# A change to a kernel

A Trainium2 kernel in raw Bass. Each change is traced through the code before it is run; then its result is given, and at the end why.

## The inputs

The reference program's inputs, by name, type and shape:

~~~text
x: float32 [12500, 32]
src: int32 [400000]
dst: int32 [400000]
edge_attr_10: float32 [400000, 10]
edge_attr_3: float32 [400000, 3]
edge_attr_32: float32 [400000, 32]
edge_weight: float32 [400000]
L1_gnn_u: float32 [1, 4]
L1_gnn_m1_g1: float32 [64]
L1_gnn_m1_b1: float32 [64]
L1_gnn_m1_w1: float32 [64, 64]
L1_gnn_m1_c1: float32 [64]
L1_gnn_m1_g2: float32 [64]
L1_gnn_m1_b2: float32 [64]
L1_gnn_m1_w2: float32 [64, 64]
L1_gnn_m1_c2: float32 [64]
L1_gnn_m1_g3: float32 [64]
L1_gnn_m1_b3: float32 [64]
L1_gnn_m1_w3: float32 [64, 64]
L1_gnn_m1_c3: float32 [64]
L1_gnn_m2_g1: float32 [96]
L1_gnn_m2_b1: float32 [96]
L1_gnn_m2_w1: float32 [96, 96]
L1_gnn_m2_c1: float32 [96]
L1_gnn_m2_g2: float32 [96]
L1_gnn_m2_b2: float32 [96]
L1_gnn_m2_w2: float32 [96, 96]
L1_gnn_m2_c2: float32 [96]
L1_gnn_m2_g3: float32 [96]
L1_gnn_m2_b3: float32 [96]
L1_gnn_m2_w3: float32 [96, 32]
L1_gnn_m2_c3: float32 [32]
L2_gnn_w: float32 [4, 32, 32]
L2_gnn_fc_w: float32 [1, 64]
L2_gnn_fc_b: float32 [1]
L2_gnn_bias: float32 [32]
L3_gnn_fc1_w1: float32 [10, 16]
L3_gnn_fc1_w2: float32 [16, 512]
L3_gnn_fc2_w1: float32 [10, 16]
L3_gnn_fc2_w2: float32 [16, 384]
~~~

## The kernel

This version passes the check below. Parts that the changes do not touch are left out, as marked.

~~~python
from contextlib import ExitStack
import numpy as np
import concourse.bass as bass
from concourse import mybir
P = 128
T = 5
SLOTS = 5
N, E, F = 12500, 400000, 32
NB = -(-N // P)
NP = NB * P
GROUPS = E // (P * T)
ITERS = GROUPS // SLOTS
COLS = E // P
GC = GROUPS // SLOTS
C2 = 2 * F
# ... lines 16 to 20 left out
I32 = mybir.dt.int32
# ... lines 22 to 24 left out
STRIPS = 3
VT = 294
VR = VT * P
SCAN = VT // STRIPS
LONG = STRIPS * P
assert VR >= NP + E // SPAN and SCAN * STRIPS == VT and SCAN <= P
ONE, FULL = 1, 16
# ... lines 32 to 46 left out
def cut(ap, **sizes):
    return ap.rearrange("p (t w) -> p t w", **sizes)
# ... lines 49 to 53 left out
    for turn in range(1, turns + 1):
# ... lines 55 to 81 left out
    first = nc.s_assert_within(word & 255, 0, HALF_WINDOWS - 1, skip_runtime_bounds_check_because="a half window's number")
# ... lines 83 to 86 left out
    first, n, further = half_window_of(nc, dve, m, s, g)
    before = further + g
# ... lines 89 to 96 left out
def sums_done(nc, dve, m, s, last="added"):
    _, n, further = half_window_of(nc, dve, m, s, GROUPS - 1)
    before = further + GROUPS - 1
    dve.wait_ge(s[last], ONE + before + n)
def split_visits_dve(nc, dve, m, s, g, acc):
    first, n, further = half_window_of(nc, dve, m, s, g)
    before = further + g
# ... lines 104 to 117 left out
    before = further + g
# ... lines 119 to 129 left out
def halves_sp(sp, m, s, width):
    odd, to = m["acc"], m["acc_moved"]
# ... lines 132 to 139 left out
def in_turn(eng, ahead, behind, peeled=0, iters=ITERS):
    def turn(i, last):
        for j in range(SLOTS):
            if not (last and j == SLOTS - 1):
                ahead(i + (j + 1) // SLOTS, (j + 1) % SLOTS)
            behind(i, j)
# ... lines 146 to 151 left out
def key_row_of(m, g, rows="key_rows"):
# ... lines 153 to 232 left out
def turn_keys_act(nc, act, m, s, cols):
    whole_tiles, banks = full_rows(cols)
    for k in range(banks):
        act.wait_ge(s["turned"], ONE + k + 1)
        whole = min(4 * P, max(whole_tiles - 4 * k, 0) * P)
        to = m["rows_turned"][:, 4 * P * k:4 * P * (k + 1)]
# ... lines 239 to 284 left out
def stage_setup(nc, m, s):
    with nc.Block() as block:
# ... lines 287 to 312 left out
        def _(dve):
# ... lines 314 to 318 left out
            nc.vector.tensor_scalar(m["ident"][:, :], m["ramp"][:, :], m["part"][:, :], None, ALU.is_equal)
            nc.vector.tensor_scalar(m["before"][:, :], m["ramp"][:, :], m["part"][:, :], None, ALU.is_gt)
# ... lines 321 to 327 left out
            with dve.Fori(0, ITERS) as i:
                for j in range(SLOTS):
                    dve.wait_ge(s["counted"][j], ONE + i)
# ... lines 331 to 342 left out
        def _(pe):
# ... lines 344 to 349 left out
            with pe.Fori(0, ITERS) as i:
                for j in range(SLOTS):
                    pe.wait_ge(s["hot"], ONE + SLOTS * i + j + 1)
                    pe.sem_inc(s["going"], 1)
# ... lines 354 to 357 left out
                    mm.then_inc(s["counted"][j], 1)
# ... lines 359 to 369 left out
class Ranks:
    def __init__(self, nc, m, s, stage, look_bank, ramp):
        self.nc, self.m, self.s, self.per, self.first = nc, m, s, RANKED[stage], RANKED_FROM[stage]
# ... lines 373 to 377 left out
    def load_sp(self, sp, i, n):
# ... lines 379 to 382 left out
        sp.dma_start(m["src_row"][n][:, :], m["src_rows"][bass.ds(g, 1), :].broadcast_to([P, T * P])).then_inc(s["src_row_in"][n], 16)
    def hot_dve(self, dve, i, n):
# ... lines 385 to 389 left out
        dve.wait_ge(s["src_row_in"][n], 16 * (i + 1))
# ... lines 391 to 396 left out
    def turn_pe(self, pe, i, n):
# ... lines 398 to 401 left out
        pe.sem_inc(s["going"], 1)
# ... lines 403 to 406 left out
    def low_act(self, act, i, n):
# ... lines 408 to 413 left out
        nc.scalar.copy(m["counts"][:, :], m["ps"][COUNT_BANK][:, 0:T * NB]).then_inc(s["rank_low"], 1)
    def look_pe(self, pe, i, n):
# ... lines 416 to 420 left out
        pe.sem_inc(s["going"], 1)
# ... lines 422 to 436 left out
    def place_dve(self, dve, i, n):
        nc, m, s = self.nc, self.m, self.s
        dve.wait_ge(s["rank_picked"], ONE + self.at(i, n) + 1)
        with nc.allow_low_precision(reason="one term of each sum is a whole number below 2 ** 24, the others are zero"):
            nc.vector.tensor_reduce(m["places"][:, self.cols(i, n)], cut(m["picked"][:, :], t=T), AX.X, ALU.add).then_inc(s["rank_placed"], 1)
RANK_SEMS = "rank_hot rank_split rank_low rank_turned rank_looked rank_picked rank_placed"
def stage_convolve(nc, m, s):
# ... lines 444 to 446 left out
    def hidden_pe(pe, i, j):
        pe.wait_ge(s["emb_in"][j], 16 * QUARTERS * (i + 1))
        pe.wait_ge(s["bent"], ONE + SLOTS * i + j)
        pe.sem_inc(s["going"], 1)
# ... lines 451 to 461 left out
    with nc.Block() as block:
        @block.vector
        def _(dve):
# ... lines 465 to 504 left out
            dve.wait_ge(s["stored"], 16)
# ... lines 506 to 514 left out
        def _(act):
# ... lines 516 to 521 left out
            for turn in (2, 3):
                act.wait_ge(s["to_root"], ONE + turn)
                nc.scalar.activation(m["root"][:, :], m["root"][:, :], ACT.Sqrt).then_inc(s["rooted"], 1)
# ... lines 525 to 527 left out
        def _(pe):
# ... lines 529 to 531 left out
            with pe.Fori(0, ITERS) as i:
                for j in range(SLOTS):
# ... lines 534 to 538 left out
                    pe.wait_ge(s["gathered"][j], 16 * T * (i + 1))
                    visits_pe(nc, pe, m, s, SLOTS * i + j, j, m["rows"][j][:, :].rearrange("p (t w) -> p t w", w=SPLIT)[:, :, 0:PIECES * WIDE], PIECES * WIDE)
        @block.sync
        def _(sp):
# ... lines 543 to 546 left out
            sp.dma_start(m["split_table"].rearrange("(b p) w -> p b w", p=P),
                         m["x_split"][:, :].rearrange("p (b w) -> p b w", w=SPLIT)).then_inc(s["stored"], 16)
            def load(i, j):
                g = SLOTS * i + j
                sp.wait_ge(s["used"][j], ONE + i)
                sp.dma_start(m["index"][j][:, :], m["src"][:, bass.ds(g * T, T)]).then_inc(s["indexed"][j], 16)
# ... lines 553 to 578 left out
            sp.wait_ge(s["stored"], 16)
# ... lines 580 to 583 left out
        def _(pool):
            pool.wait_ge(s["stored"], 16)
            with pool.Fori(0, ITERS) as i:
                for j in range(SLOTS):
                    pool.wait_ge(s["indexed"][j], 16 * (i + 1))
                    pool.wait_ge(s["used"][j], ONE + i)
                    pool.sem_inc(s["going"], 1)
                    for t in range(T):
# ... lines 592 to 594 left out
                        ).then_inc(s["gathered"][j], 16)
H = 64
W96 = F + H
CHUNK = 500
NCHUNKS = N // CHUNK
SLOPE = 0.1
def norm_columns(nc, dve, link, s, turn, c, count, gain, shift_in, d):
# ... lines 602 to 608 left out
    reciprocal_root(nc, dve, link, s, turn, var)
# ... lines 610 to 612 left out
def stage_bases(nc, m, s):
# ... lines 614 to 616 left out
    with nc.Block() as block:
        @block.vector
        def _(dve):
            link = Chain(dve, s["step"])
# ... lines 621 to 632 left out
            to, at = far, near
            while d < NB:
                link(nc.vector.tensor_copy(to[:, 0:d], at[:, 0:d]))
                link(nc.vector.tensor_tensor(to[:, d:NB], at[:, d:NB], at[:, 0:NB - d], ALU.add))
                to, at = at, to
                d *= 2
            link(nc.vector.tensor_tensor(at, at, total, ALU.subtract))
            link(nc.vector.tensor_tensor(at, at, m["ps"][0][:, 0:NB], ALU.add))
            link(nc.vector.tensor_copy(m["row_base"][:, :], at))
            link(nc.vector.tensor_scalar(base[:, 0, :], at, float(SPAN), None, ALU.mult))
            for t in range(1, T):
                link(nc.vector.tensor_tensor(base[:, t, :], base[:, t - 1, :], lanes[:, t - 1, :], ALU.add))
        @block.tensor
        def _(pe):
# ... lines 647 to 652 stand in the diff
    product = lambda: m["banks"][0:H, 4 * 512:4 * 512 + T * P]
    ranks = Ranks(nc, m, s, 1, 7, lambda n: m["ramp"][:, 0:n])
    with nc.Block() as block:
        @block.sync
        def _(sp):
            sp.dma_start(m["x_table"].rearrange("(b p) f -> p b f", p=P), x).then_inc(s["stored"], 16)
            for k, name in enumerate(("m1_w1", "m1_c1", "m1_g1", "m1_b1")):
                sp.dma_start(m["sb_" + name][:, :], m[name]).then_inc(s["weights"], 16)
            def load(i, j):
# ... lines 662 to 669 stand in the diff
                ranks.load_sp(sp, 0, n)
            with sp.Fori(1, ITERS) as i:
                for j in range(SLOTS):
                    load(i, j)
                    if j % 2 and j // 2 < ranks.per:
                        ranks.load_sp(sp, i, j // 2)
            sp.wait_ge(s["stored"], 16)
        @block.gpsimd
        def _(pool):
            pool.wait_ge(s["stored"], 16)
            with pool.Fori(0, ITERS) as i:
                for j in range(SLOTS):
                    pool.wait_ge(s["indexed"][j], 16 * (i + 1))
                    pool.wait_ge(s["turned"][j], ONE + i)
                    pool.sem_inc(s["going"], 1)
                    for t in range(T):
                        nc.gpsimd.indirect_dma_start(
                            out=m["rows"][j][:, t * C2:t * C2 + F], out_offset=None, in_=m["x_table"],
                            in_offset=bass.IndirectOffsetOnAxis(ap=m["index"][j][:, t:t + 1], axis=0),
                        ).then_inc(s["gathered"][j], 16)
        @block.vector
        def _(dve):
            link = Chain(dve, s["step"])
            link(nc.vector.tensor_tensor(tmp, x, rep(m["out_deg"][:, :], 2, F), ALU.mult))
            link(nc.vector.tensor_reduce(m["sums"][:, 0:F], m["tmp"][:, :].rearrange("p (b f) -> p f b", f=F), AX.X, ALU.add))
            link(nc.vector.tensor_tensor(tmp, tmp, x, ALU.mult))
            nc.vector.tensor_reduce(m["sums"][:, F:C2], m["tmp"][:, :].rearrange("p (b f) -> p f b", f=F), AX.X,
                                    ALU.add).then_inc(s["node_sums"], 1)
            dve.wait_ge(s["totals"], ONE + 1)
            for k in range(2):
                row = m["total_row"][0:1, k * C2:(k + 1) * C2]
                nc.vector.tensor_copy(row[:, 0:F], m["ps"][0][0:1, k * F:(k + 1) * F])
                ins = nc.vector.tensor_copy(row[:, F:C2], m["attr_sum"][0:1, k * F:(k + 1) * F])
            ins.then_inc(s["rowed"], 1)
            dve.wait_ge(s["columns"], ONE + 1)
            link(nc.vector.tensor_copy(m["bn"][0:C2, 0:2], m["ps"][0][0:C2, 0:2]))
            dve.wait_ge(s["weights"], 64)
            norm_columns(nc, dve, link, s, 1, m["bn"], E, m["sb_m1_g1"][:, :], m["sb_m1_b1"][:, :], C2)
            nc.vector.tensor_scalar(m["w"][0:C2, 0:H], m["sb_m1_w1"][:, :], m["bn"][0:C2, 2:3], None, ALU.mult).then_inc(s["folded"], 1)
            dve.wait_ge(s["shifted"], ONE + 1)
            link(nc.vector.tensor_tensor(m["bias"][0:H, 0:1], m["sb_m1_c1"][:, :], m["ps"][0][0:H, 0:1], ALU.add))
            nc.vector.tensor_scalar(m["bias"][0:H, 1:2], m["bias"][0:H, 0:1], SLOPE, None, ALU.mult).then_inc(s["biased"], 1)
            def flip(i, j):
                k = j % 2
                dve.wait_ge(s["turned"][j], ONE + i + 1)
                dve.wait_ge(s["multiplied"], ONE + (SLOTS * i + max(j - 1, 0)))
                nc.vector.tensor_copy(m["flipped"][k][:, 0:512], m["ps"][0][0:C2, :])
                nc.vector.tensor_copy(m["flipped"][k][:, 512:], m["ps"][1][0:C2, 0:P]).then_inc(s["flipped"], 1)
            def bend(i, j):
# ... lines 719 to 721 left out
                dve.wait_ge(s["lifted"], ONE + g + 1)
                dve.wait_ge(s["a1_out"][j], FULL + 16 * i)
                a1 = m["a1"][j]
                nc.vector.scalar_tensor_tensor(a1[:, :], product(), m["bias"][0:H, 0:1], m["lift"][j % 2][:, :], ALU.add, ALU.max
                                               ).then_inc(s["a1_made"], 1)
                if j >= SLOTS - ranks.per:
                    ranks.place_dve(dve, i, j - (SLOTS - ranks.per))
                dve.wait_ge(s["a1_made"], ONE + g + 1)
                nc.vector.bn_stats(m["stats"][:, bass.ds(g * 12, 6)], a1[:, 0:512])
                nc.vector.bn_stats(m["stats"][:, bass.ds(g * 12 + 6, 6)], a1[:, 512:]).then_inc(s["counted"], 1)
                if j < ranks.per:
                    ranks.hot_dve(dve, i, j)
            in_turn(dve, flip, bend, peeled=1)
            dve.wait_ge(s["counted"], ONE + GROUPS)
            nc.vector.bn_aggr(m["a1_stats"][0:H, 0:2], m["stats"][:, :])
# ... lines 737 to 744 stand in the diff
                    nc.scalar.activation(m["lift"][j % 2][:, :], product(), ACT.Identity, bias=m["bias"][0:H, 1:2],
                                         scale=SLOPE).then_inc(s["lifted"], 1)
                    act.wait_ge(s["a1_made"], ONE + g + 1)
# ... lines 748 to 753 stand in the diff
        def _(pe):
            pe.wait_ge(s["node_sums"], ONE + 1)
            nc.tensor.matmul(m["ps"][0][:, 0:C2], m["ones"][:, :], m["sums"][:, :], start=True, stop=True).then_inc(s["totals"], 1)
            pe.wait_ge(s["rowed"], ONE + 1)
            for k in range(2):
                mm = nc.tensor.matmul(m["ps"][0][0:C2, k:k + 1], m["total_row"][0:1, k * C2:(k + 1) * C2], m["ones"][0:1, 0:1],
                                      start=True, stop=True)
            mm.then_inc(s["columns"], 1)
            pe.wait_ge(s["folded"], ONE + 1)
            nc.tensor.matmul(m["ps"][0][0:H, 0:1], m["sb_m1_w1"][:, :], m["bn"][0:C2, 3:4], start=True, stop=True).then_inc(s["shifted"], 1)
# ... lines 764 to 770 stand in the diff
                    to = m["ps"][t // 4][0:C2, (t % 4) * P:(t % 4 + 1) * P]
                    mm = nc.tensor.transpose(to, m["rows"][j][:, t * C2:(t + 1) * C2], m["ident"][:, :])
                mm.then_inc(s["turned"][j], 1)
            def multiply(i, j):
                g = SLOTS * i + j
                pe.wait_ge(s["flipped"], ONE + g + 1)
                pe.wait_ge(s["a1_made"], ONE + g)
                pe.sem_inc(s["going"], 1)
                flipped = m["flipped"][j % 2]
                nc.tensor.matmul(m["ps"][4][0:H, :], m["w"][0:C2, 0:H], flipped[:, 0:512], start=True, stop=True)
                nc.tensor.matmul(m["ps"][5][0:H, 0:P], m["w"][0:C2, 0:H], flipped[:, 512:],
                                 start=True, stop=True).then_inc(s["multiplied"], 1)
                if 1 <= j < 1 + ranks.per:
                    ranks.turn_pe(pe, i, j - 1)
                if 2 <= j < 2 + ranks.per:
                    ranks.look_pe(pe, i, j - 2)
            in_turn(pe, turn, multiply, peeled=1)
# ... lines 788 to 800 left out
def marks_pool(nc, pool, m, s):
# ... lines 802 to 805 left out
    for b in range(NB):
        nc.gpsimd.indirect_dma_start(
            out=m["mark_dram"], out_offset=bass.IndirectOffsetOnAxis(ap=m["row_base"][:, b:b + 1], axis=0),
# ... lines 809 to 811 left out
def stage_edges_second(nc, m, s):
    W = H + 1
    with nc.Block() as block:
        @block.sync
        def _(sp):
            for name in ("m1_w2", "m1_g2", "m1_b2"):
                sp.dma_start(m["sb_" + name][:, :], m[name]).then_inc(s["weights"], 16)
            sp.dma_start(m["sb_m1_c2"][:, :], m["m1_c2"].broadcast_to([P, H])).then_inc(s["weights"], 16)
            sp.dma_start(m["keys"][:, :], m["keys_dram"]).then_inc(s["weights"], 16)
# ... lines 821 to 824 left out
        def _(act):
# ... lines 826 to 829 left out
            def lift(i, j):
# ... lines 831 to 833 left out
                nc.scalar.activation(m["lift2"][:, :], m["ps"][j % 2][:, 0:T * H], ACT.Copy, scale=SLOPE).then_inc(s["lifted"], 1)
            def square(i, j, again):
# ... lines 836 to 840 left out
                nc.scalar.square(cut(m["ps"][5][:, 0:T * H], t=T), cut(m["rows"][j][:, 0:T * W], t=T)[:, :, 0:H]).then_inc(s["squared"], 1)
# ... lines 842 to 854 left out
        def _(dve):
# ... lines 856 to 868 left out
            dve.wait_ge(s["weights"], 80)
            norm_columns(nc, dve, link, s, 1, m["a1_stats"], None, m["sb_m1_g2"][:, :], m["sb_m1_b2"][:, :], H)
            link(nc.vector.tensor_scalar(m["w"][0:H, 0:H], m["sb_m1_w2"][:, :], m["a1_stats"][0:H, 2:3], None, ALU.mult))
            nc.vector.tensor_copy(m["wide_shift"][0:H, :], m["a1_stats"][0:H, 3:4].broadcast_to([H, P])).then_inc(s["folded"], 1)
            dve.wait_ge(s["shifted"], ONE + 1)
            link(nc.vector.tensor_tensor(m["w"][H:H + 1, 0:H], m["sb_m1_c2"][H:H + 1, :], m["ps"][0][H:H + 1, 0:H], ALU.add))
            nc.vector.nop().then_inc(s["biased"], 1)
            def ahead(i, j):
                g = SLOTS * i + j
                first_hot(nc, m, g, j).then_inc(s["first_hot"], 1)
                dve.wait_ge(s["lifted"], ONE + g + 1)
                nc.vector.tensor_tensor(cut(m["rows"][j][:, 0:T * W], t=T)[:, :, 0:H], cut(m["ps"][j % 2][:, 0:T * H], t=T),
                                        cut(m["lift2"][:, :], t=T), ALU.max).then_inc(s["a2_made"], 1)
# ... lines 882 to 894 left out
        def _(pe):
            pe.wait_ge(s["folded"], ONE + 1)
            nc.tensor.matmul(m["ps"][0][:, 0:H], m["wide_shift"][0:H, :], m["sb_m1_w2"][:, :], start=True, stop=True).then_inc(s["shifted"], 1)
            pe.wait_ge(s["biased"], ONE + 1)
# ... lines 899 to 921 left out
def stage_nodes(nc, m, s):
    W = H + 1
    SW = SLAB * P
    with nc.Block() as block:
        @block.sync
        def _(sp):
            for name in m["node_weights"]:
                sp.dma_start(m["sb_" + name][:, :], m[name]).then_inc(s["weights"], 16)
            sp.wait_ge(s["cleared"], ONE + 1)
            sp.dma_start(m["c3_row"][H:H + 1, :], m["m1_c3"]).then_inc(s["weights"], 16)
        @block.scalar
        def _(act):
            roots_act(nc, act, s, 1, m["bn3"][0:H, 1:2])
            with act.Fori(0, SLABS) as i:
                act.wait_ge(s["turned"], ONE + i)
                nc.scalar.copy(m["acc_slab"][:, :], m["acc"][:, bass.ds(i * SLAB * W, SLAB * W)])
                nc.scalar.copy(m["x_slab"][:, :], m["x"][:, bass.ds(i * SLAB * F, SLAB * F)]).then_inc(s["slab"], 1)
            roots = [m["bn_agg"][0:H, 1:2], m["bn_x"][0:F, 1:2], m["bn_h"][0:W96, 1:2], m["bn_h"][0:W96, 1:2]]
            for layer in range(3):
                for turn in ((2, 3), (4,), (5,))[layer]:
                    act.wait_ge(s["to_root"], ONE + turn)
                    nc.scalar.activation(roots[turn - 2], roots[turn - 2], ACT.Sqrt).then_inc(s["rooted"], 1)
                act.wait_ge(s["biased"], ONE + layer + 1)
                with act.Fori(0, NCHUNKS) as c:
                    act.wait_ge(s["product"], ONE + layer * NCHUNKS + c + 1)
                    if layer < 2:
                        act.wait_ge(s["bent"], ONE + layer * NCHUNKS + c)
                        nc.scalar.activation(m["node_lift"][:, :], m["ps"][0][0:W96, 0:CHUNK], ACT.Identity,
                                             bias=m["bias96"][0:W96, :]).then_inc(s["lifted"], 1)
                    else:
                        nc.scalar.activation(m["x_turned"][:, bass.ds(c * CHUNK, CHUNK)], m["ps"][0][0:F, 0:CHUNK],
                                             ACT.Identity, bias=m["bias96"][0:F, :]).then_inc(s["lifted"], 1)
            act.wait_ge(s["lifted"], ONE + 3 * NCHUNKS)
            with act.Fori(0, SLABS) as i:
                act.wait_ge(s["turned_back"], ONE + i)
                nc.scalar.copy(m["out_slab"][:, :], m["x_turned"][:, bass.ds(i * SW, SW)]).then_inc(s["slab"], 1)
            act.wait_ge(s["to_root"], ONE + 6)
            nc.scalar.activation(m["root"][:, :], m["root"][:, :], ACT.Sqrt).then_inc(s["rooted"], 1)
        @block.vector
        def _(dve):
# ... lines 962 to 965 left out
            dve.wait_ge(s["totals"], ONE + 1)
            link(nc.vector.tensor_copy(m["bn3"][0:H, 0:1], m["ps"][0][0:H, 0:1]))
            link(nc.vector.tensor_copy(m["bn3"][0:H, 1:2], m["square_sum"][0:H, :]))
            dve.wait_ge(s["weights"], 16 * (len(m["node_weights"]) + 1))
# ... lines 970 to 972 left out
            nc.vector.nop().then_inc(s["folded"], 1)
            dve.wait_ge(s["w3_made"], ONE + 1)
            nc.vector.tensor_tensor(m["w3"][0:W, :], m["ps"][0][0:W, 0:H], m["c3_row"][0:W, :], ALU.add).then_inc(s["w3_out"], 1)
            with dve.Fori(0, SLABS) as i:
                dve.wait_ge(s["turned"], ONE + i + 1)
# ... lines 978 to 981 left out
                nc.vector.tensor_copy(m["x_turned"][:, bass.ds(i * SW + 512, SW - 512)], m["ps"][3][0:F, 0:SW - 512]
                                      ).then_inc(s["flipped"], 1)
# ... lines 984 to 999 left out
            nc.vector.nop().then_inc(s["folded"], 1)
            for layer in range(3):
                wide = W96 if layer < 2 else F
                dve.wait_ge(s["shifted"], ONE + layer + 1)
                c_in = (m["sb_m2_c1"], m["sb_m2_c2"], m["sb_m2_c3"])[layer]
                nc.vector.tensor_tensor(m["bias96"][0:wide, :], m["ps"][6][0:wide, 0:1], c_in[:, :], ALU.add).then_inc(s["biased"], 1)
                if layer == 2:
                    break
                with dve.Fori(0, NCHUNKS) as c:
                    n = layer * NCHUNKS + c
                    dve.wait_ge(s["lifted"], ONE + n + 1)
# ... lines 1011 to 1020 left out
                nc.vector.nop().then_inc(s["folded"], 1)
# ... lines 1022 to 1029 left out
        def _(pe):
            pe.wait_ge(s["summed"], ONE + 1)
            nc.tensor.matmul(m["ps"][0][0:H, 0:1], m["sums"][:, 0:H], m["ones"][:, 0:1], start=True, stop=True).then_inc(s["totals"], 1)
            pe.wait_ge(s["folded"], ONE + 1)
            nc.tensor.matmul(m["ps"][0][0:W, 0:H], m["fold3"][:, :], m["sb_m1_w3"][:, :], start=True, stop=True).then_inc(s["w3_made"], 1)
            pe.wait_ge(s["w3_out"], ONE + 1)
            with pe.Fori(0, SLABS) as i:
                pe.wait_ge(s["slab"], ONE + i + 1)
                pe.wait_ge(s["flipped"], ONE + i)
                pe.sem_inc(s["going"], 1)
# ... lines 1040 to 1043 left out
                mm.then_inc(s["turned"], 1)
                pe.wait_ge(s["flipped"], ONE + i + 1)
                pe.wait_ge(s["agg_out"], ONE + i)
                pe.sem_inc(s["going"], 1)
# ... lines 1048 to 1050 left out
            for layer in range(3):
                wide = W96 if layer < 2 else F
                pe.wait_ge(s["folded"], ONE + layer + 2)
# ... lines 1054 to 1059 left out
                mm.then_inc(s["shifted"], 1)
                with pe.Fori(0, NCHUNKS) as c:
                    cols = bass.ds(c * CHUNK, CHUNK)
                    pe.wait_ge(s["lifted"], ONE + layer * NCHUNKS + c)
                    pe.sem_inc(s["going"], 1)
                    to = m["ps"][0][0:wide, 0:CHUNK]
# ... lines 1066 to 1071 left out
            with pe.Fori(0, SLABS) as i:
                pe.wait_ge(s["slab"], ONE + SLABS + i + 1)
                pe.wait_ge(s["added"], ONE + i)
                pe.sem_inc(s["going"], 1)
# ... lines 1076 to 1079 left out
def stage_attention_tables(nc, m, s):
    with nc.Block() as block:
        @block.sync
        def _(sp):
            sp.dma_start(m["sb_w_out"][:, :], m["att_w_out"]).then_inc(s["weights"], 16)
            sp.dma_start(m["sb_fc"][:, :], m["att_fc"]).then_inc(s["weights"], 16)
            sp.dma_start(m["sb_fc_b"][:, :], m["att_fc_b"].broadcast_to([P, 1])).then_inc(s["weights"], 16)
            sp.dma_start(m["mark_rows"][:, :], m["mark_dram"].rearrange("(q r) k -> q (r k)", q=SCAN)).then_inc(s["marked"], 16)
            sp.wait_ge(s["own_done"], ONE + 1)
            sp.dma_start(m["own_dram"].rearrange("(b p) h -> p b h", p=P), m["u_own"][:, :].rearrange("p (b h) -> p b h", h=HEADS)
                         ).then_inc(s["stored"], 16)
# ... lines 1091 to 1094 left out
            sp.dma_start(m["first_dram"].rearrange("(q c) w -> q (c w)", q=SCAN), m["first_blocks"][:, :]).then_inc(s["stored"], 16)
            sp.wait_ge(s["stored"], 32)
            firsts = m["first_dram"].rearrange("v w -> (v w)").unsqueeze(0)
            sp.dma_start(m["first_row"][0:1, :], firsts).then_inc(s["stored"], 16)
            sp.dma_start(m["first_wide"][:, :], firsts.broadcast_to([P, VT])).then_inc(s["stored"], 16)
            sp.wait_ge(s["stored"], 64)
        @block.tensor
        def _(pe):
            pe.wait_ge(s["weights"], 48)
# ... lines 1104 to 1111 left out
                pe.sem_inc(s["going"], 1)
# ... lines 1113 to 1118 left out
                pe.sem_inc(s["going"], 1)
# ... lines 1120 to 1143 left out
        def _(dve):
# ... lines 1145 to 1188 left out
            turned = m["ps"][4][:, 0:STRIPS * SCAN].rearrange("p (c q) -> p q c", q=SCAN)
# ... lines 1190 to 1222 left out
        rows = m["rows"][j][:, :].rearrange("p (t c) -> p t c", t=T)
        for k, (first, last) in enumerate(OF_BANK):
# ... lines 1225 to 1229 left out
        first, n, further = half_window_of(nc, pe, m, s, g)
# ... lines 1231 to 1233 left out
        pe.sem_inc(s["going"], 1)
# ... lines 1235 to 1241 left out
            pe.sem_inc(s["going"], 1)
# ... lines 1243 to 1301 left out
def stage_attention_weigh(nc, m, s):
# ... lines 1303 to 1305 left out
    of_tiles = lambda j: m["rows"][j][:, :].rearrange("p (v e c) -> p v e c", v=VG, c=XA)
# ... lines 1307 to 1338 left out
        nc.vector.tensor_reduce(of_heads(now("totals", n)), logits(j).rearrange("p v e h -> p v h e"), AX.X, ALU.add).then_inc(s["totalled"], 1)
# ... lines 1340 to 1344 left out
    with nc.Block() as block:
# ... lines 1346 to 1378 left out
        def _(act):
# ... lines 1380 to 1382 left out
            def turn(i, j):
                n = VSLOTS * i + j
                act.wait_ge(s["shifted"], ONE + n + 1)
                nc.scalar.activation(m["logits"][j][:, :], m["logits"][j][:, :], ACT.Exp).then_inc(s["exped"], 1)
# ... lines 1387 to 1506 left out
        rows = m["rows"][j][:, :].rearrange("p (v w) -> p v w", w=W)
# ... lines 1508 to 1512 left out
        nc.vector.tensor_tensor(rows[:, :, HF:W], now("totals", n).rearrange("p (v h) -> p v h", h=HEADS), factors, ALU.mult
                                ).then_inc(s["scaled"], 1)
# ... lines 1515 to 1529 left out
        pe.sem_inc(s["going"], 1)
# ... lines 1531 to 1608 left out
                pe.sem_inc(s["going"], 1)
# ... lines 1610 to 1614 left out
                pe.sem_inc(s["going"], 1)
# ... lines 1616 to 1627 left out
    window, words, first, visits = m["window"][0:1, :], m["turn_words"][0:1, :], m["row_first"][0:1, :], m["row_visits"][0:1, :]
# ... lines 1629 to 1639 left out
def stage_directions(nc, m, s):
    with nc.Block() as block:
        @block.sync
        def _(sp):
# ... lines 1644 to 1647 left out
            for c in range(3):
                to = slice((c + 1) * P, (c + 2) * P)
# ... lines 1650 to 1669 left out
        def _(dve):
# ... lines 1671 to 1675 left out
            to = m["tmp"][:, :].rearrange("p (b f) -> p b f", f=F)
# ... lines 1677 to 1708 left out
            place = m["unit_int"][:, 0:1]
# ... lines 1710 to 1716 left out
HALVES = ((0, 3 * P), (3 * P, 2 * P))
def stage_tensor_product(nc, m, s):
# ... lines 1719 to 1722 left out
    columns = lambda half: slice(HALVES[half][0], sum(HALVES[half]))
# ... lines 1724 to 1778 left out
        rows = m["rows_x"][j][:, :].rearrange("p (t b w) -> p t b w", t=T, b=4)
# ... lines 1780 to 1827 left out
        nc.vector.tensor_tensor(part, u[:, :, 0:3, K16:2 * K16], rep(r, 3, K16), ALU.mult).then_inc(s["multiplied"], 1)
# ... lines 1829 to 1837 left out
            nc.vector.tensor_tensor(m["first"][2 * half + pair][:, :].rearrange("p (k e) -> p k e", k=2), bank_pair(4 + 2 * pair, width),
                                    rep(m["h1"][j][:, columns(half)], 1, 2), ALU.mult).then_inc(s["weighted"], 1)
# ... lines 1840 to 1865 left out
        rows = cut(m["rows"][j][:, :], t=T)
# ... lines 1867 to 1870 left out
        rows = cut(m["rows"][j][:, :], t=T)
# ... lines 1872 to 1876 left out
    def dve_turned_further(dve, i, j, n):
        def turned(k):
# ... lines 1879 to 1982 left out
    def pe_turn_inputs(pe, i, j, half):
        g = SLOTS * i + j
        pe.wait_ge(s["prepared"], ONE + g + 1)
        pe.wait_ge(s["flipped"], ONE + 2 * g + half)
        first, width = HALVES[half]
        for t in range(width // P):
            mm = nc.tensor.transpose(m["ps"][0][:, t * P:(t + 1) * P], m["u"][:, first + t * P:first + (t + 1) * P], m["ident"][:, :])
        mm.then_inc(s["turned"], 1)
# ... lines 1991 to 2001 left out
    def pe_first_visit(pe, i, j):
# ... lines 2003 to 2007 left out
        pe_product(sums_at(0), cut(m["rows"][j][:, :], t=T), m["onehot"][j % 3]).then_inc(s["first_summed"], 1)
    def pe_further_visits(pe, i, j, n):
        with pe.If(n > 1):
# ... lines 2011 to 2014 left out
            pe.sem_inc(s["going"], 1)
            with pe.Fori(1, visits) as k:
                pe.wait_ge(s["more_hot"], ONE + further + k)
                pe_product(sums_at(1), cut(m["rows"][j][:, :], t=T), m["onehot_more"]).then_inc(s["summed"], 1)
                pe.wait_ge(s["added"], ONE + further + k)
    def pe_own(pe, i, j, first):
# ... lines 2021 to 2023 left out
        if not (isinstance(i, int) and g == 0):
            pe.wait_ge(s["flipped"], ONE + 2 * g)
        pe.sem_inc(s["going"], 1)
# ... lines 2027 to 2030 left out
    def pe_own_further(pe, i, j, n):
        g = SLOTS * i + j
        of_block = lambda b: m["x_pieces"][:, bass.ds(b * OWN, OWN)]
        with pe.If(n > 1):
            begin, visits, further = half_window_of(nc, pe, m, s, g)
            with pe.Fori(1, visits) as k:
                b = nc.s_assert_within(begin + k, 0, HALF_WINDOWS - 1, skip_runtime_bounds_check_because="visits end in the last window")
                pe.wait_ge(s["more_turned"], ONE + further + k)
                pe.sem_inc(s["going"], 1)
# ... lines 2040 to 2074 left out
    with nc.Block() as block:
        @block.sync
        def _(sp):
# ... lines 2078 to 2086 left out
            sp.dma_start(m["out"], m["x"][:, :]).then_inc(s["stored"], 16)
            sp.wait_ge(s["stored"], 16)
        @block.gpsimd
        def _(pool):
            with pool.Fori(0, ITERS) as i:
                for j in range(SLOTS):
                    pool.wait_ge(s["indexed"][j], 16 * (i + 1))
                    pool.wait_ge(s["copied"][j], ONE + i)
                    pool.sem_inc(s["going_pool"], 1)
                    for t in range(T):
# ... lines 2097 to 2099 left out
                        ).then_inc(s["gathered"][j], 16)
# ... lines 2101 to 2159 left out
def build(nc, d):
    with ExitStack() as ctx:
# ... lines 2162 to 2182 left out
        def sems(stage, plain, slotted=""):
            if taken:
                nc.clear_and_free_semaphores(list(taken))
                nc.all_engine_barrier()
                taken.clear()
            def sem(name, slot=""):
                taken.append(nc.alloc_semaphore(name=f"{stage}_{name}{slot}"))
                if name in RECYCLED:
                    cell = primed[0]
                    primed[0] += 1
                    nc.sync.dma_start(m["scrap"][0:1, cell:cell + 1], m["dst"][0:1, 0:1]).then_inc(taken[-1], FULL)
                elif name not in FROM_ZERO:
                    nc.sync.sem_inc(taken[-1], ONE)
                return taken[-1]
            s = {}
            for n in plain.split():
                s[n] = sem(n)
            for n in slotted.split():
                s[n] = [sem(n, j) for j in range(SLOTS)]
            nc.all_engine_barrier()
            return s
# ... lines 2204 to 2217 left out
        with ExitStack() as scope:
            for name, shape in (("m1_w1", [C2, H]), ("m1_c1", [H, 1]), ("m1_g1", [C2, 1]), ("m1_b1", [C2, 1]),
                                ("m1_w2", [H, H]), ("m1_g2", [H, 1]), ("m1_b2", [H, 1]), ("m1_c2", [P, H])):
                sb("sb_" + name, shape[1], parts=shape[0], into=scope)
# ... lines 2222 to 2225 left out
            with ExitStack() as inner:
                sb("zeros", P, BF16, into=inner); sb("zero_row", 512, BF16, into=inner)
                sb("ints", COLS, I32, into=inner); sb("src_int", COLS, I32, into=inner)
                m["hot_low"] = [inner.enter_context(nc.sbuf_tensor(f"hot_low{j}", [P, T * P], BF16)) for j in range(SLOTS)]
                m["hot_high"] = [inner.enter_context(nc.sbuf_tensor(f"hot_high{j}", [P, T * NB], BF16)) for j in range(SLOTS)]
                m["attr"] = [inner.enter_context(nc.sbuf_tensor(f"attr{j}", [P, T * F], F32)) for j in range(SLOTS)]
                m["attr_square"] = [inner.enter_context(nc.sbuf_tensor(f"attr_square{j}", [P, T * F], F32)) for j in range(SLOTS)]
                stage_setup(nc, m, sems("setup", "going squared step zero loaded x_loaded iota hot histogram", "counted attr_in attr_used"))
            with ExitStack() as inner:
                sb("spans", NB, into=inner); sb("span_quotient", NB, I32, into=inner); sb("span_total", NB, into=inner)
                m["base_sum"] = [inner.enter_context(nc.sbuf_tensor(f"base_sum{k}", [P, NB], F32)) for k in range(2)]
                stage_bases(nc, m, sems("bases", "step spanned prefixed"))
            def rank_tiles(into, n):
                for name, cols, dt in (("hot_low", T * P, BF16), ("hot_high", T * NB, BF16), ("equal", T * P, BF16), ("src_row", T * P, I32)):
                    m[name] = [into.enter_context(nc.sbuf_tensor(f"{name}_{nc.next_id()}", [P, cols], dt)) for k in range(n)]
            with ExitStack() as turns:
                hot_tiles(turns, BF16)
                with ExitStack() as inner:
                    sb("ints", COLS, I32, into=inner); sb("floats", COLS, into=inner); sb("keys_int", COLS, I32, into=inner)
                    sb("least", GROUPS, into=inner); sb("most", GROUPS, into=inner)
                    sb("wide", SLOTS, into=inner); sb("win", 3 * SLOTS, into=inner); sb("win_int", 3 * SLOTS, I32, into=inner); sb("words", SLOTS, I32, into=inner)
                    stage_windows(nc, m, sems("window", "loaded step extremes turned counted prefixed tabled stored"))
                with ExitStack() as inner:
                    sb("firsts_int", GROUPS, I32, into=inner); sb("firsts", GROUPS, into=inner); sb("odd", GROUPS, into=inner)
                    sb("turn_words", GROUPS, I32, parts=1, into=inner); sb("row_first", GROUPS, I32, parts=1, into=inner); sb("row_visits", GROUPS, I32, parts=1, into=inner)
                    sb("rows_turned", full_rows(COLS)[1] * 4 * P, into=inner)
                    stage_keys(nc, m, sems("keys", "loaded step keyed worded stored turned copied key_out"))
                with ExitStack() as inner:
                    m["rows"] = [inner.enter_context(nc.sbuf_tensor(f"rows{j}", [P, T * SPLIT], BF16)) for j in range(SLOTS)]
                    m["index"] = [inner.enter_context(nc.sbuf_tensor(f"index{j}", [P, T], I32)) for j in range(SLOTS)]
                    m["emb"] = [inner.enter_context(nc.sbuf_tensor(f"emb{j}", [P, QE], F32)) for j in range(SLOTS)]
                    m["layer"] = [inner.enter_context(nc.sbuf_tensor(f"layer{j}", [P, QE], F32)) for j in range(SLOTS)]
                    sb("acc_moved", NB * (F + 1), into=inner)
                    m["key_row"] = [m["acc_moved"][:, j * T * P:(j + 1) * T * P] for j in range(SLOTS)]
                    m["hot_turned"] = [inner.enter_context(nc.sbuf_tensor(f"hot_turned{j}", [P, T * P], BF16)) for j in range(SLOTS)]
                    sb("w_hidden", 2 * K16, into=inner); sb("x_split", NB * SPLIT, BF16, into=inner); sb("joined", WIDE, into=inner)
                    rank_tiles(inner, RANKED[0])
                    stage_convolve(nc, m, sems("conv", RANK_SEMS + " to_root rooted going going_sp step cleared scaled gained stored windows first_hot more_hot summed added all_added halves_in "
                                               "weights_in scaled_hidden bent", "gathered indexed used emb_in hidden hidden_out key_in hot_turned hot_out turned_out src_row_in"))
            with ExitStack() as inner:
# ... lines 2266 to 2278 stand in the diff
                sb("square_acc", T * H, into=inner); sb("lift2", T * H, into=inner)
                hot_tiles(inner, F32); sb("wide_shift", P, into=inner); sb("acc_moved", NB * (H + 1), into=inner)
                sb("blank", STRIPS * SPAN * XA, into=inner); sb("no_marks", 2 * LONG, into=inner); sb("marks", 2 * NB, into=inner)
                stage_edges_second(nc, m, sems(
                    "second", "step to_root rooted weights folded shifted biased lifted a2_made squared squares_used square_totals unit_rows "
                    "windows first_hot more_hot summed added going all_added halves_in blanked blank_out marked numbered scattered", "products a1_in"))
        with ExitStack() as inner:
            shapes = dict(m1_w3=[H, H], m1_g3=[H, 1], m1_b3=[H, 1], m2_g1a=[H, 1], m2_b1a=[H, 1], m2_w1a=[H, W96],
                          m2_g1x=[F, 1], m2_b1x=[F, 1], m2_w1x=[F, W96], m2_c1=[W96, 1], m2_g2=[W96, 1], m2_b2=[W96, 1],
                          m2_w2=[W96, W96], m2_c2=[W96, 1], m2_g3=[W96, 1], m2_b3=[W96, 1], m2_w3=[W96, F], m2_c3=[F, 1])
            m["node_weights"] = tuple(shapes)
            for name, (parts, cols) in shapes.items():
                sb("sb_" + name, cols, parts=parts, into=inner)
            sb("h", NP, parts=W96, into=inner); sb("x_turned", NP, parts=F, into=inner)
# ... lines 2293 to 2297 left out
            sb("fold3", H + 1, parts=H, into=inner); sb("w3", H, into=inner); sb("c3_row", H, into=inner)
            sb("wa", W96, parts=H, into=inner); sb("wx", W96, parts=F, into=inner); sb("wh", W96, parts=W96, into=inner)
            sb("bias96", 1, into=inner); sb("sums", H, into=inner)
            stage_nodes(nc, m, sems("nodes", "step to_root rooted going weights cleared turned slab product bent lifted biased turned_back summed totals folded w3_made w3_out flipped agged agg_out measured shifted added"))
        whole.close()
        sb("scanned", LONG, parts=SCAN, into=attention); sb("row_keys", VT, into=attention); sb("row_sources", VT, I32, into=attention)
        sb("first_row", VT, I32, parts=1, into=attention)
        for name in ("tops", "totals", "factors"):
            sb(name, VT * HEADS, into=attention)
        with ExitStack() as scope:
            sb("row_pieces", HALF_WINDOWS * PIECES * XA, BF16, into=scope); sb("part_at", NB, into=scope)
            with ExitStack() as inner:
                sb("sb_w_out", HEADS * F, parts=F, into=inner); sb("sb_fc", 2, parts=F, into=inner); sb("sb_fc_b", 1, into=inner)
                sb("vectors", 2 * HEADS, parts=F, into=inner); sb("x_slab", SLAB * F, into=inner); sb("x_turned_slab", SLAB * P, parts=F, into=inner)
                sb("u_own", NB * HEADS, into=inner); sb("left", HALF_WINDOWS * XA, into=inner); sb("mark_rows", 2 * LONG, parts=SCAN, into=inner)
                sb("scan_tmp", LONG, parts=SCAN, into=inner); sb("carry_row", 2 * P, parts=1, into=inner); sb("carry", 1, parts=SCAN, into=inner)
                sb("first_blocks", STRIPS, I32, parts=SCAN, into=inner); sb("first_wide", VT, I32, into=inner); sb("wide_floats", VT, into=inner)
                stage_attention_tables(nc, m, sems(
                    "tables", "weights stored step vectors_made vectors_out slab flipped going turned logits logits_out own_done marked halves_in "
                    "last_made last_turned carried carry_turned keyed keys_turned"))
            with ExitStack() as inner:
# ... lines 2319 to 2321 left out
                m["rows"] = [inner.enter_context(nc.sbuf_tensor(f"rows_{nc.next_id()}", [P, T * XA], F32)) for j in range(SLOTS)]
                m["place_now"] = [inner.enter_context(nc.sbuf_tensor(f"place_now_{nc.next_id()}", [P, T], I32)) for j in range(SLOTS)]
                stage_attention_scatter(nc, m, sems("att_scatter", "going going_sp going_dve going_pool windows owned joined more_owned more_turned",
                                                    "turned_in key_in place_now scattered"))
        with ExitStack() as inner:
# ... lines 2327 to 2329 left out
            stage_attention_weigh(nc, m, sems("att_weigh", "going_pool most sums owned bent topped shifted exped weighed pool_weighed totalled summed",
                                              "row_in own_in source_now rows_free vec_out"))
        with ExitStack() as inner:
# ... lines 2333 to 2337 left out
            stage_attention_tops(nc, m, sems("att_tops", "step turned edged edges_turned rowed edges_back fallen turned_back made"))
        with ExitStack() as inner:
# ... lines 2340 to 2344 left out
            stage_attention_unite(nc, m, sems("att_unite", "to_root rooted weights step going going_sp slab turned flipped result result_out windows numbered scaled summed added",
                                              "vec_in"))
        attention.close()
        with ExitStack() as scope:
# ... lines 2349 to 2353 left out
            with ExitStack() as inner:
# ... lines 2355 to 2357 left out
                stage_directions(nc, m, sems("dirs", "halves_in aimed loaded weights stored step cleared permuted to_root rooted"))
            with ExitStack() as inner:
# ... lines 2360 to 2364 left out
                m["first"] = [inner.enter_context(nc.sbuf_tensor(f"first{q}", [P, 2 * HALVES[q // 2][1]], F32)) for q in range(4)]
# ... lines 2366 to 2372 left out
                stage_tensor_product(nc, m, sems(
# ... lines 2374 to 2379 left out
def laid_out(x, src, dst, edge_attr_10, edge_attr_3, edge_attr_32, edge_weight, **w):
# ... lines 2381 to 2387 left out
    out = dict(
# ... lines 2389 to 2391 left out
        edge_attr=by_group(edge_attr_32), edge_vec=by_group(edge_attr_3), edge_weight=by_group(edge_weight),
# ... lines 2393 to 2435 left out
~~~

## The check

Each version is built for the chip and then run in the instruction-level simulator with its race detector on. The run must end, and the outputs must be finite and agree with the reference within bounds. A version can fail by a data race, a semaphore race, a deadlock, NaN or inf, wrong values, a read of memory that it has not written, or a refusal by the build. The simulator fills memory that was never written with NaN and refuses most reads of bytes that still belong to an earlier tile.

## Change 1, to the kernel above

~~~diff
--- before.py
+++ after.py
@@ -647,6 +647,7 @@
             pe.wait_ge(s["spanned"], ONE + 1)
             nc.tensor.matmul(m["ps"][0][:, 0:NB], m["before"][:, :], m["spans"][:, :], start=True, stop=True)
             nc.tensor.matmul(m["ps"][1][:, 0:NB], m["ones"][:, :], m["spans"][:, :], start=True, stop=True).then_inc(s["prefixed"], 1)
+PLACED_AHEAD = 3
 def stage_edges_first(nc, m, s):
     x = m["x"][:, :].rearrange("p (b f) -> p b f", f=F)
     tmp = m["tmp"][:, :].rearrange("p (b f) -> p b f", f=F)
@@ -662,8 +663,9 @@
                 g = SLOTS * i + j
                 sp.wait_ge(s["turned"][j], ONE + i)
                 sp.dma_start(m["index"][j][:, :], m["src"][:, bass.ds(g * T, T)]).then_inc(s["indexed"][j], 16)
-                sp.dma_start(cut(m["rows"][j][:, :], t=T)[:, :, F:C2],
-                             cut(m["edge_attr"][:, bass.ds(g * T * F, T * F)], t=T)).then_inc(s["attr_in"][j], 16)
+                if not (isinstance(i, int) and i == 0):
+                    sp.wait_ge(s["attr_placed"], ONE + g - SLOTS + 1)
+                sp.dma_start(m["attr"][j][:, :], m["edge_attr"][:, bass.ds(g * T * F, T * F)]).then_inc(s["attr_in"][j], 16)
             for j in range(SLOTS):
                 load(0, j)
             for n in range(ranks.per):
@@ -737,8 +739,11 @@
         @block.scalar
         def _(act):
             roots_act(nc, act, s, 1, m["bn"][0:C2, 1:2])
-            act.wait_ge(s["biased"], ONE + 1)
-            with act.Fori(0, ITERS) as i:
+            def place(i, j):
+                act.wait_ge(s["attr_in"][j], 16 * (i + 1))
+                act.wait_ge(s["turned"][j], ONE + i)
+                nc.scalar.copy(cut(m["rows"][j][:, :], t=T)[:, :, F:C2], cut(m["attr"][j][:, :], t=T)).then_inc(s["attr_placed"], 1)
+            def turn(i, last):
                 for j in range(SLOTS):
                     g = SLOTS * i + j
                     act.wait_ge(s["multiplied"], ONE + g + 1)
@@ -748,6 +753,13 @@
                     act.dma_start(m["a1_dram"][bass.ds(g, 1)].rearrange("g h e -> (g h) e"), m["a1"][j][:, :]).then_inc(s["a1_out"][j], 16)
                     if 1 <= j < 1 + ranks.per:
                         ranks.low_act(act, i, j - 1)
+                    if not last or j + PLACED_AHEAD < SLOTS:
+                        place(i + (j + PLACED_AHEAD) // SLOTS, (j + PLACED_AHEAD) % SLOTS)
+            for j in range(PLACED_AHEAD):
+                place(0, j)
+            with act.Fori(0, ITERS - 1) as i:
+                turn(i, False)
+            turn(ITERS - 1, True)
             for j in range(SLOTS):
                 act.wait_ge(s["a1_out"][j], FULL + 16 * ITERS)
         @block.tensor
@@ -764,7 +776,7 @@
             pe.wait_ge(s["biased"], ONE + 1)
             def turn(i, j):
                 pe.wait_ge(s["gathered"][j], 16 * T * (i + 1))
-                pe.wait_ge(s["attr_in"][j], 16 * (i + 1))
+                pe.wait_ge(s["attr_placed"], ONE + SLOTS * i + j + 1)
                 pe.wait_ge(s["flipped"], ONE + SLOTS * i + j)
                 pe.sem_inc(s["going"], 1)
                 for t in range(T):
@@ -2266,13 +2278,13 @@
                 def slots(name, cols, dt=F32, parts=P):
                     m[name] = [inner.enter_context(nc.sbuf_tensor(f"{name}_{nc.next_id()}", [parts, cols], dt))
                                for _ in range(SLOTS)]
-                slots("rows", T * C2); slots("index", T, I32); slots("a1", T * P, parts=H)
+                slots("rows", T * C2); slots("index", T, I32); slots("a1", T * P, parts=H); slots("attr", T * F)
                 m["lift"] = [inner.enter_context(nc.sbuf_tensor(f"lift{j}", [H, T * P], F32)) for j in range(2)]
                 m["flipped"] = [inner.enter_context(nc.sbuf_tensor(f"flipped{k}", [C2, T * P], F32)) for k in range(2)]
                 rank_tiles(inner, RANKED[1])
                 sb("stats", GROUPS * 12, parts=H, into=inner)
                 sb("bn", 8, into=inner); sb("bias", 2, into=inner); sb("sums", C2, into=inner); sb("total_row", 2 * C2, into=inner)
-                stage_edges_first(nc, m, sems("first", RANK_SEMS + " step to_root rooted going stored weights node_sums totals rowed columns folded shifted biased multiplied flipped lifted a1_made counted", "gathered indexed turned attr_in a1_out src_row_in"))
+                stage_edges_first(nc, m, sems("first", RANK_SEMS + " step to_root rooted going stored weights node_sums totals rowed columns folded shifted biased multiplied flipped lifted a1_made counted attr_placed", "gathered indexed turned attr_in a1_out src_row_in"))
             ranking.close()
             with ExitStack() as inner:
                 slots("rows", T * (H + 1)); slots("a1", T * P, parts=H + 1)
~~~

### Trace

1. The hunks in order.
- Hunk 1 adds the constant `PLACED_AHEAD = 3`.
- Hunk 2, SP `load`: edge attributes now go to a new tile `m["attr"][j]` instead of columns F:C2 of `m["rows"][j]`. From the second turn on there is a wait on the new semaphore `attr_placed`.
- Hunks 3 and 4, ScalarE: the `biased` wait and the plain `Fori` go. `place` copies `attr[j]` into `rows[j][..., F:C2]`, three groups ahead, and the last turn is peeled.
- Hunk 5, PE `turn`: it waits on `attr_placed` in place of `attr_in[j]`.
- Hunk 6: `slots("attr", T * F)` and the semaphore name `attr_placed`.

2. Names and initial values. `slots("attr", T * F)` makes five [128, 160] fp32 tiles under `m["attr"]`, rebinding the setup stage's name in a later scope; nothing printed uses the setup tiles after that. `sems` adds ONE to a semaphore unless its name is in RECYCLED or FROM_ZERO. Those sets are left out, but a new name is not put in either by this diff, so `attr_placed` starts at 1. The allocations stand before the call of `sems`, which ends with `nc.all_engine_barrier()`, so the first DMA into reused addresses starts after earlier stages. The growth is 5 × 640 = 3200 bytes per partition; the stage's total cannot be formed from printed lines.

3. Who writes `attr[j]` before the first read? `load(0, j)` writes it and increments `attr_in[j]` by 16. `place(0, j)` waits `attr_in[j] >= 16 * (0 + 1)`. The Trainium skill, on DMA, says that only the full 16 means all data landed, and each slot has its own semaphore. Two loads of one slot must then not be in flight together. For i = 1, j = 0, g = 5, SP waits `ONE + 5 - 5 + 1`, which is 2: one placement done, that of group 0. `place(0, 0)` had passed its `attr_in` wait by then. For g = 624 the wait is 1 + 620, so placement 619 (slot 4, previous turn) is done. The same wait covers the overwrite of `attr[j]` after its read.

4. Are the placements in group order, so that a count identifies a group? ScalarE places 0, 1, 2 first. In the loop, j = 0 gives (0 + 3) // 5 = 0, so (i, 3); j = 1 gives (i, 4); j = 2, 3, 4 give (i+1, 0), (i+1, 1), (i+1, 2). With i from 0 to 123 that is 3 + 620 = 623 placements, the last being (124, 2). The peeled turn places only while j + 3 < 5: (124, 3) and (124, 4). The total is 625 = GROUPS, with each exactly once and in order. The increment hangs on the copy itself, so it marks completion.

5. Access to `rows[j]`. The copy writes columns F:C2 of each t; the gathers write `t * C2:t * C2 + F`. These bytes are disjoint. The last reader is the transpose, which ends with `mm.then_inc(s["turned"][j], 1)`; `place` waits `turned[j] >= ONE + i`, meaning i transposes of the slot are complete. At i = 0 that is the initial 1, with no earlier reader. Forward, `turn` in PE waits `ONE + SLOTS * i + j + 1`: for group 7 it is 9, or 8 placements, 0 to 7. Both directions are held.

6. Does losing `act.wait_ge(s["biased"], ONE + 1)` leave the read of `m["bias"][0:H, 1:2]` unordered? The first activation waits `multiplied >= ONE + 0 + 1`. That increment comes from a PE matmul issued behind `pe.wait_ge(s["biased"], ONE + 1)`, and `biased` is attached to the DVE instruction that writes that column. The chain DVE, PE, ScalarE replaces the direct wait. The early copies touch neither `bias` nor PSUM.

7. Could the new order of ScalarE work form a cycle with PE and DVE? PE runs turn(g+1) before multiply(g); DVE runs flip(g+1) before bend(g). Turn(g+1) needs placement g+1, which stands at the end of ScalarE's trip g-2. That trip needs `multiplied` for g-2 and `a1_made` for g-2. PE issues multiply(g-2) ahead of turn(g), and DVE runs bend(g-2) ahead of flip(g). Numbers: turn(4) needs placement 4, at the end of trip 1, which needs multiply(1) and bend(1); both lie earlier in their queues. At the start, turns 0, 1 and 2 use the placements before the loop, which need only loads 0 to 2 and `roots_act`'s completion, fed by DVE's prologue. Turn 3 needs trip 0, hence multiply(0), which PE issues right after turn(1).

8. Does a placement wait on something too late? Placement g+3 at the end of trip g needs turned(g-2), which is past since multiply(g) was seen. It also needs load g+3: that wants turned(g-2) and placement g-2, both past.

9. SP's queue also holds `ranks.load_sp(sp, i, j // 2)`, whose wait is in a left-out line. Load(1, 2), group 7, stands behind load_sp(1, 0) and is wanted at the end of trip 4. The latest rank step of (0, 0) printed is `place_dve` in bend `SLOTS - ranks.per`; that index is 3 if `per` is 2, and 4 if `per` is 1. Bend(3) needs `lifted` of trip 3; bend(4) needs `lifted` of trip 4, issued before that trip's `place`. Load(1, 4), group 9, wanted in trip 6, stands behind load_sp(1, 1), whose latest use is bend(4). No cycle shows.

10. `low_act` keeps its place before `place`. At trip g it depends on `turn_pe` at multiply(g) and `hot_dve` at a bend one earlier; `look_pe` at multiply(g) depends on trip g-1's `low_act`, which precedes placement g+2. Placement g+1, ahead of that, closes by step 8. Its body is partly left out, and in the peeled turn it receives an integer i; its printed semaphore arguments do not depend on the kind of i. `bass.ds(g, 1)` with integer g has a counterpart in `load(0, j)`.

11. Legality and values. `nc.scalar.copy` reads and writes SBUF, fp32 to fp32, both cut as [128, 5, 32] with unit inner step and aligned 4-byte starts. The skill, on ScalarE, says copy sits in every table set, so neither Sqrt nor Identity conflicts. The source DMA takes [128, 160] into [128, 160], and `cut` yields the same (t, w) split as the former direct load, so values are unchanged. The printed writes of the neighbours on ScalarE go to `lift`, `counts` and DRAM, none overlapping `rows`.

12. Weighing. No fault was met. The riskiest new access is the copy into `rows[j]` beside the transposes of the previous turn, closed by `act.wait_ge(s["turned"][j], ONE + i)`. The overwrite of `attr[j]` is closed by `sp.wait_ge(s["attr_placed"], ONE + g - SLOTS + 1)`. What remains open is the space total and the hidden rank waits; the forecast is that this version passes.

Verdict before the run: it passes the check (chance of passing: 88 in 100).

### Result

The version passed the check. It also gave the right result on a Trainium2 chip.

## Why change 1 passed

A near version was refused by the build:

~~~text
AssertionError: matmul: the stationary operand (lhsT) lowers to [[320, 128], [160, 2], [1, 32]], which must be a [K, M] pattern with exactly one free dimension (got 3 dims including the partition dim); slice or rearrange lhsT so its free dims merge (the compiler back end: "RHS AP can only have one free dimension")
  line 752, in stage_edges_first: @block.tensor
  line 786, in _: in_turn(pe, turn, multiply, peeled=1)
  line 146, in in_turn: ahead(0, 0)
  line 771, in turn: mm = nc.tensor.transpose(to, m["rows"][j][:, :].rearrange("p (k t f) -> p t k f", k=2, t=T)[:, t], m["ident"][:, :])
~~~

From that version to this one (the hunks that bear on the fault; 4 others are left out):

~~~diff
--- before.py
+++ after.py
@@ -663,5 +664,7 @@
                 sp.wait_ge(s["turned"][j], ONE + i)
                 sp.dma_start(m["index"][j][:, :], m["src"][:, bass.ds(g * T, T)]).then_inc(s["indexed"][j], 16)
-                sp.dma_start(m["rows"][j][:, T * F:], m["edge_attr"][:, bass.ds(g * T * F, T * F)]).then_inc(s["attr_in"][j], 16)
+                if not (isinstance(i, int) and i == 0):
+                    sp.wait_ge(s["attr_placed"], ONE + g - SLOTS + 1)
+                sp.dma_start(m["attr"][j][:, :], m["edge_attr"][:, bass.ds(g * T * F, T * F)]).then_inc(s["attr_in"][j], 16)
             for j in range(SLOTS):
                 load(0, j)
@@ -684,5 +687,5 @@
                     for t in range(T):
                         nc.gpsimd.indirect_dma_start(
-                            out=m["rows"][j][:, t * F:(t + 1) * F], out_offset=None, in_=m["x_table"],
+                            out=m["rows"][j][:, t * C2:t * C2 + F], out_offset=None, in_=m["x_table"],
                             in_offset=bass.IndirectOffsetOnAxis(ap=m["index"][j][:, t:t + 1], axis=0),
                         ).then_inc(s["gathered"][j], 16)
@@ -737,6 +740,9 @@
         def _(act):
             roots_act(nc, act, s, 1, m["bn"][0:C2, 1:2])
-            act.wait_ge(s["biased"], ONE + 1)
-            with act.Fori(0, ITERS) as i:
+            def place(i, j):
+                act.wait_ge(s["attr_in"][j], 16 * (i + 1))
+                act.wait_ge(s["turned"][j], ONE + i)
+                nc.scalar.copy(cut(m["rows"][j][:, :], t=T)[:, :, F:C2], cut(m["attr"][j][:, :], t=T)).then_inc(s["attr_placed"], 1)
+            def turn(i, last):
                 for j in range(SLOTS):
                     g = SLOTS * i + j
@@ -764,10 +777,10 @@
             def turn(i, j):
                 pe.wait_ge(s["gathered"][j], 16 * T * (i + 1))
-                pe.wait_ge(s["attr_in"][j], 16 * (i + 1))
+                pe.wait_ge(s["attr_placed"], ONE + SLOTS * i + j + 1)
                 pe.wait_ge(s["flipped"], ONE + SLOTS * i + j)
                 pe.sem_inc(s["going"], 1)
                 for t in range(T):
                     to = m["ps"][t // 4][0:C2, (t % 4) * P:(t % 4 + 1) * P]
-                    mm = nc.tensor.transpose(to, m["rows"][j][:, :].rearrange("p (k t f) -> p t k f", k=2, t=T)[:, t], m["ident"][:, :])
+                    mm = nc.tensor.transpose(to, m["rows"][j][:, t * C2:(t + 1) * C2], m["ident"][:, :])
                 mm.then_inc(s["turned"][j], 1)
             def multiply(i, j):
~~~

The place where the near version broke is the stationary operand of the PE transpose. The rule comes from the message: lhsT must be "a [K, M] pattern with exactly one free dimension".

The near version loads each group's attributes as one run, `m["rows"][j][:, T * F:]`, with node features packed in front by `t * F:(t + 1) * F`. Tile t's 64 columns are then two runs of 32 standing 160 apart, so the transpose reads `"p (k t f) -> p t k f"`, which lowers to [[320, 128], [160, 2], [1, 32]]: two free dimensions, refused.

This version keeps the one-run load but sends it to `m["attr"][j]`. The `nc.scalar.copy` in `place` interleaves it into columns F:C2, and gathers write `t * C2:t * C2 + F`. The transpose operand `m["rows"][j][:, t * C2:(t + 1) * C2]` is therefore one contiguous run of 64.

The extra hop is ordered four ways. `attr_in[j] >= 16 * (i + 1)` keeps the copy behind the load. `turned[j] >= ONE + i` keeps the copy behind the slot's previous transposes. `attr_placed >= ONE + SLOTS * i + j + 1` keeps the transpose behind the copy. SP's `ONE + g - SLOTS + 1` keeps the reload behind the copy's read. No run shows these waits removed (not run).

The trace in hindsight. The forecast was right. Steps 3 to 5 decided it: placements come in group order, 3 + 620 + 2 = 625, and each reuse of `attr[j]` and `rows[j]` has a wait. 

Steps 9 and 10 rested partly on left-out waits in `load_sp`, `low_act` and `look_pe`; step 2 on the unprinted RECYCLED and FROM_ZERO and on a space total that could not be formed. The result settles the space doubt and shows no deadlock in the simulated run or on the chip.

Step 11 checked the copy's operands but not the transpose's one-free-dimension rule, which is where the near version fell; that line is unchanged from the passing kernel.

To carry over. When a tile's layout is changed to make a DMA contiguous, lower each matmul or transpose lhsT that reads it and count its free dimensions: outside `perf_mode=DoubleRow`, one is allowed. If a staging copy restores the layout, check the waits on both sides of the copy.
